# A change to a kernel

A Trainium2 kernel in raw Bass. Each change is traced through the code before it is run; then its result is given, and at the end why.

## The inputs

From the reference program:

~~~python
kernel_name = 'mk_decoder_preln_d1_seqx_r8_de60f3'
~~~

The reference program's inputs, by name, type and shape:

~~~text
x: float32 [8, 128, 256]
ctx_512: float32 [8, 128, 64]
L0_attn_Wq: float32 [256, 2048]
L0_attn_Wk: float32 [256, 2048]
L0_attn_Wv: float32 [256, 2048]
L0_attn_Wo: float32 [2048, 256]
L0_attn_betas: float32 [1, 16, 1, 128]
L0_xattn_Wq: float32 [256, 256]
L0_xattn_Wkv_expand: float32 [512, 64]
L0_xattn_Wout: float32 [256, 256]
L0_ffn_gate_kernel: float32 [256, 8]
L0_ffn_w0_kernel: float32 [8, 256, 512]
L0_ffn_w1_kernel: float32 [8, 256, 512]
L0_ffn_wo_kernel: float32 [8, 512, 256]
~~~

## The kernel

This version passes the check below. Parts that the changes do not touch are left out, as marked.

~~~python
from contextlib import ExitStack
import concourse.bass as bass
from concourse import mybir
# ... lines 4 to 9 stand in the diff
ACT = mybir.ActivationFunctionType
AX = mybir.AxisListType
P = 128
BANK = 512
B, S, D = 8, 128, 256
KD = D // P
H, DK, SEG = 16, 128, 64
L = 64
NE = 8
# ... lines 19 to 21 left out
TOK = HB * S
# ... lines 23 to 28 left out
ATT_SCALE = 1.0 / float(DK) ** 0.5
class Core:
    def __init__(self, nc, ctx):
        self.nc, self.ctx = nc, ctx
        self.psum = ctx.enter_context(nc.psum_tensor("psum", [P, 8 * BANK], F32))
        self.bank = [self.psum[:, i * BANK:(i + 1) * BANK] for i in range(8)]
        self.x_sb = self.sb("x_sb", [P, B, D], F32)
        self.ident = self.sb("ident", [P, P], F32)
        self.ident_b = self.sb("ident_b", [P, P], BF16)
        self.eps = self.sb("eps", [P, 1], F32)
        self.xn = self.sb("xn", [P, B, D], F32)
# ... lines 40 to 43 left out
        self.wq = self.sb("x_wq", [P, KD, D], F32)
        self.wout = self.sb("x_wout", [P, KD, D], F32)
        self.k_t = self.sb("x_k_t", [P, KD, B * S], F32)
# ... lines 47 to 58 stand in the diff
    def sb(self, name, shape, dt, ctx=None):
        return (ctx or self.ctx).enter_context(self.nc.sbuf_tensor(name, shape, dt))
    def sem(self, name):
        return self.ctx.enter_context(self.nc.semaphore(name))
# ... lines 63 to 65 left out
class Head:
    def __init__(self, half, first, loop=None):
        turns = loop if loop is not None else 0
        self.half, self.j, self.looped = half, first % TURN, loop is not None
        self.member, self.slot = self.j % GH, self.j // GH
        self.h = turns * TURN + first
        self.n = turns * TURN + (first + half * H)
        self.pair = turns * (TURN // GH) + (first + half * H) // GH
        self.quad = turns + (first + half * H) // TURN
# ... lines 75 to 81 left out
def head_steps(eng, step):
    for half in range(HALVES):
        step(Head(half, 0))
        with eng.Fori(0, H // TURN - 1) as turn:
            for first in range(1, 1 + TURN):
                step(Head(half, first, turn))
        for h in range(H - 3, H):
            step(Head(half, h))
def attention_phase(c, x, betas_t, wqk, wv, wo, ctx_t, xwq_t, xwkv_t, xwout_t, gate_w):
    nc = c.nc
    phase = ExitStack()
    def sb(name, shape, dt):
        return c.sb(name, shape, dt, phase)
    ctx_in = sb("a_ctx", [L, B, S], F32)
    wkv = sb("a_wkv", [L, 2 * D], F32)
    xt_hi = sb("a_xt_hi", [P, KD, B * S], F32R)
# ... lines 98 to 101 left out
    wo_hi = sb("a_wo_hi", [P, H, D], F32R)
    wo_lo = sb("a_wo_lo", [P, H, D], F32R)
# ... lines 104 to 111 left out
    gate = sb("a_gate", [DK, 2, H], F32)
# ... lines 113 to 130 left out
    q_ps, k_ps = c.bank[0], c.bank[1]
    soft_ps = c.bank[2][:, 0:HB * SEG].rearrange("p (j g t) -> p j g t", j=HP, g=2)
    lin_ps = c.bank[3][:, 0:HP * (SEG + 1)].rearrange("p (j t) -> p j t", j=HP)
    t_ps = c.bank[4][:, :].rearrange("p (j g s) -> p j g s", j=HP, g=4)
    near_ps = c.bank[5][:, :].rearrange("p (b g s) -> p b g s", b=HB, g=2)
    far_ps = c.bank[7][:, 0:HB * SEG].rearrange("p (b s) -> p b s", b=HB)
    v_ps = c.bank[6].rearrange("p (b n) -> p b n", b=2)
    o_ps = [c.bank[7][:, 0:D], c.bank[6][:, 0:D]]
# ... lines 139 to 144 stand in the diff
    att_hi_ready, att_hi_rest, att_lo_ready = sem("att_hi_ready"), sem("att_hi_rest"), sem("att_lo_ready")
    ln_chain, var_ready, std_ready, xn_ready = sem("ln_chain"), sem("var_ready"), sem("std_ready"), sem("xn_ready")
    xt_done, xt_hi_ready, xt_lo_ready = sem("xt_done"), sem("xt_hi_ready"), sem("xt_lo_ready")
# ... lines 148 to 164 left out
    def wo_quarter(q):
        flat = slice(q * (H // 4) * D, (q + 1) * (H // 4) * D)
        hi, lo = (t[:, :, :].rearrange("p h n -> p (h n)")[:, flat] for t in (wo_hi, wo_lo))
        return wo_raw[q // 2][:, (q % 2) * (H // 4) * D:(q % 2 + 1) * (H // 4) * D], hi, lo
# ... lines 169 to 180 left out
    def queries_at(b, seg):
        low = (b + seg) % 2 == 0
        return slice(0, SEG) if low else slice(SEG, 2 * SEG)
# ... lines 184 to 187 left out
    with nc.Block() as block:
        @block.sync
        def _(sp):
            xv = x.rearrange("b s d -> s b d")
            def load_qk(h, slot):
                sp.dma_start(qk_raw[:, slot, :], wqk[bass.ds(h, 1)].rearrange("a p n -> (a p) n")).then_inc(qk_loaded[slot], 16)
            def load_wv(g, slot):
                sp.dma_start(wv_raw[:, slot, :, :], wv[bass.ds(g, 1)].rearrange("a p (k n) -> (a p) k n", k=KD)).then_inc(wv_loaded[slot], 16)
            sp.dma_start(c.x_sb[:, 0:HB, :], xv[:, 0:HB, :]).then_inc(x_loaded[0], 16)
            sp.dma_start(c.x_sb[:, HB:B, :], xv[:, HB:B, :]).then_inc(x_loaded[1], 16)
# ... lines 198 to 204 left out
            sp.dma_start(c.wq[:, :, :], xwq_t.rearrange("(k p) n -> p k n", p=P)).then_inc(cross_loaded, 16)
            sp.dma_start(c.wout[:, :, :], xwout_t.rearrange("(k p) n -> p k n", p=P)).then_inc(cross_loaded, 16)
            sp.dma_start(c.gate[:, :, :], gate_w.rearrange("(k p) e -> p k e", p=P)).then_inc(cross_loaded, 16)
            def step(s):
                if s.follows(2):
                    ahead = s.h + 2 if s.looped else (s.h + 2) % H
                    sp.wait_ge(qk_lo_ready, s.n + 1)
                    load_qk(ahead, s.j % 2)
                if s.member == 0 and s.follows(4):
                    sp.wait_ge(wv_lo_ready, s.pair + 1)
                    load_wv(s.next_pair(2), s.slot)
            head_steps(sp, step)
            sp.wait_ge(cross_loaded, 48)
        @block.gpsimd
        def _(pool):
            pool.dma_start(gate_in[:, :], betas_t).then_inc(gate_loaded, 16)
            pool.memset(c.ident[:, :], 0.0).then_inc(ident_zeroed, 1)
# ... lines 222 to 226 left out
            for m in (c.ident, c.ident_b):
                pool.affine_select(out=m[:, :], in_=m[:, :], compare_op=ALU.not_equal, fill=1.0, base=0,
                                   pattern=[[-1, P]], channel_multiplier=1).then_inc(consts_ready, 1)
            for seg in range(2):
                pool.wait_ge(consts_ready, 3 + seg)
                rows = mask[seg * SEG:(seg + 1) * SEG, :, :].rearrange("p b (c r) -> p b c r", c=H)
                pool.affine_select(out=rows, in_=rows, compare_op=ALU.is_ge, fill=MASKED, base=0,
                                   pattern=[[0, HB], [-1, H], [-H, SEG // H]], channel_multiplier=1).then_inc(consts_ready, 1)
            pool.wait_ge(consts_ready, 5)
            pool.affine_select(out=in_offsets(mixed_b[:, :]), in_=in_offsets(mixed_b[:, :]), compare_op=ALU.not_equal, fill=1.0,
                               base=0, pattern=[[-SEG, 2], [-1, H], [-H, SEG // H]], channel_multiplier=1).then_inc(consts_ready, 1)
            pool.wait_ge(consts_ready, 6)
            def split_qk(n, slot):
                pool.wait_ge(qk_hi_ready, n + 1)
                pool.tensor_tensor(qk_lo[:, slot, :], qk_raw[:, slot, :], qk_hi[:, slot, :], ALU.subtract).then_inc(qk_lo_ready, 1)
            def split_wv(group, slot):
                pool.wait_ge(wv_hi_ready, group + 1)
                pool.tensor_tensor(wv_lo[:, slot, :, :], wv_raw[:, slot, :, :], wv_hi[:, slot, :, :],
                                   ALU.subtract).then_inc(wv_lo_ready, 1)
            def cross_constants(pool):
                consts = c.x_consts
                pool.memset(c.x_mask[:, :, :], 0.0).then_inc(consts, 1)
                pool.memset(c.parity[:, :], 0.0).then_inc(consts, 1)
                pool.wait_ge(consts, 2)
                pool.affine_select(out=c.x_mask[:, :, :], in_=c.x_mask[:, :, :], compare_op=ALU.is_ge, fill=MASKED, base=0,
                                   pattern=[[0, 4], [-1, S]], channel_multiplier=1).then_inc(consts, 1)
                n = 3
                for odd in range(2):
                    col = c.parity[:, odd:odd + 1]
                    for start in range(HD * odd, P, 2 * HD):
                        for base, fill in ((start, CROSS_SCALE), (start + HD, 0.0)):
                            if base < P:
                                pool.wait_ge(consts, n)
                                pool.affine_select(out=col, in_=col, compare_op=ALU.is_gt, fill=fill, base=base,
                                                   pattern=[[0, 1]], channel_multiplier=-1).then_inc(consts, 1)
                                n += 1
                c.n_x_consts = n
            def router_constants(pool):
# ... lines 265 to 281 stand in the diff
            split_qk(1, 1)
            split_wv(1, 1)
            cross_constants(pool)
            router_constants(pool)
            def step(s):
                if quarter_at(s) is not None:
# ... lines 288 to 290 left out
                    pool.tensor_tensor(lo, raw, hi, ALU.subtract).then_inc(wo_lo_ready, 1)
            head_steps(pool, step)
        @block.scalar
        def _(act):
            act.dma_start(wkv[:, :], xwkv_t).then_inc(kv_loaded, 16)
            act.dma_start(ctx_in[:, :, :], ctx_t.rearrange("b l s -> l b s")).then_inc(kv_loaded, 16)
            def std_of(half):
                some = slice(half * HB, (half + 1) * HB)
                act.wait_ge(var_ready, half + 1)
                act.activation(c.std[:, some], c.meanvar[:, some, 1], ACT.Sqrt, bias=c.eps[:, :]).then_inc(std_ready, 1)
# ... lines 301 to 313 left out
            def cross_copy(some):
                for n in some:
# ... lines 316 to 319 left out
                    act.activation(out, c.bank[KV_BANKS[n % 3]][:, :], ACT.Copy).then_inc(kv_copied, 1)
# ... lines 321 to 357 left out
            def split_att(b):
                if b % HB == 0:
                    act.wait_ge(att_ready, (b // HB + 1) * H * 2)
                    rows = slice(0, H)
                else:
                    act.wait_ge(memory_added, (b // HB + 1) * H)
                    rows = slice(0, 2 * H)
                if b >= 2:
                    act.wait_ge(out_done, b - 1)
                act.activation(by_offset(att_hi, b)[:, :, rows, :], att_by_offset(b)[:, :, rows, :], ACT.Copy).then_inc(att_hi_ready, 1)
            def gate_products(h, n):
                act.wait_ge(near_done, n + 1)
                act.activation(att_of(h, 0), near_ps[:, :, 1, :], ACT.Copy, scale=gate[:, 1, bass.ds(h, 1)]).then_inc(att_ready, 1)
                act.wait_ge(far_done, n + 1)
                act.activation(att_of(h, 1), far_ps, ACT.Copy, scale=gate[:, 1, bass.ds(h, 1)]).then_inc(att_ready, 1)
# ... lines 373 to 415 left out
        def _(dve):
            dve.memset(sigma[:, :, :, :], 1.0 / DK).then_inc(fills_ready, 1)
            def statistics(half):
                dve.wait_ge(x_loaded[half], 16)
# ... lines 420 to 426 left out
            def normalise(half):
                some = slice(half * HB, (half + 1) * HB)
                dve.wait_ge(std_ready, half + 1)
                dve.reciprocal(c.rstd[:, some], c.std[:, some]).then_inc(ln_chain, 1)
                dve.wait_ge(ln_chain, 2 * half + 2)
                for b in range(half * HB, (half + 1) * HB):
                    dve.tensor_scalar(c.xn[:, b, :], c.x_sb[:, b, :], c.meanvar[:, b, 0:1], c.rstd[:, b:b + 1],
                                      ALU.subtract, ALU.mult).then_inc(xn_ready, 1)
            def transposed_x(half):
                for k in range(KD):
                    dve.wait_ge(xt_hi_ready, half * KD + k + 1)
                    hi, lo = (in_offsets(t[:, k, half * TOK:(half + 1) * TOK]) for t in (xt_hi, xt_lo))
                    dve.tensor_tensor(lo, in_rows(c.bank[4 + k]), hi, ALU.subtract).then_inc(xt_lo_ready, 1)
            def sigma_of(n):
                dve.wait_ge(expneg_ready, n + 1)
                dve.scalar_tensor_tensor(out=sigma[:, :, :, 0:SEG], in0=linear_in, scalar=1.0, in1=exp_neg[:, :, :, :],
                                         op0=ALU.add, op1=ALU.max).then_inc(sigma_ready, 1)
# ... lines 444 to 449 left out
            dve.tensor_scalar(gate_exp[:, :, :], gate_exp[:, :, :], 1.0, None, ALU.add).then_inc(gate_made, 1)
            dve.wait_ge(gate_made, 1)
            dve.reciprocal(gate[:, :, :], gate_exp[:, :, :]).then_inc(gate_made, 1)
            sigma_of(0)
            transposed_x(1)
            def step(s):
# ... lines 456 to 459 left out
                dve.tensor_reduce(row_max[:, :, :], soft_ps, AX.X, ALU.max).then_inc(max_ready, 1)
                dve.wait_ge(max_ready, s.n + 1)
                dve.tensor_tensor(shifted[:, :, :, :], soft_ps, row_max[:, :, :].unsqueeze(3).to_broadcast([P, HP, 2, SEG]),
                                  ALU.subtract).then_inc(shifted_ready, 1)
# ... lines 464 to 466 left out
                dve.tensor_reduce(sums[:, 0:HB], probs[:, :, :, :].rearrange("p j g t -> p (j g) t"), AX.X,
                                  ALU.add).then_inc(sums_ready, 1)
# ... lines 469 to 476 left out
                dve.tensor_tensor(weights[:, :, 0, :], lin_ps[:, :, 0:SEG],
                                  inv[:, HB:HB + HP].unsqueeze(2).to_broadcast([P, HP, SEG]), ALU.mult).then_inc(weights_ready, 1)
# ... lines 479 to 496 left out
            def split_qk(n, slot):
                dve.wait_ge(qk_hi_ready, n + 1)
                dve.tensor_tensor(qk_lo[:, slot, :], qk_raw[:, slot, :], qk_hi[:, slot, :], ALU.subtract).then_inc(qk_lo_ready, 1)
            def split_wv(group, slot):
                dve.wait_ge(wv_hi_ready, group + 1)
                dve.tensor_tensor(wv_lo[:, slot, :, :], wv_raw[:, slot, :, :], wv_hi[:, slot, :, :],
                                  ALU.subtract).then_inc(wv_lo_ready, 1)
            def add_memory(h, n):
                dve.wait_ge(att_ready, n * 2 + 2)
                out = att_of(h, 1)
                dve.scalar_tensor_tensor(out=out, in0=near_ps[:, :, 0, :], scalar=gate[:, 0, bass.ds(h, 1)],
                                         in1=out, op0=ALU.mult, op1=ALU.add).then_inc(memory_added, 1)
            def split_att(b):
                if b % HB == 0:
                    rows = slice(H, 2 * H)
# ... lines 512 to 514 left out
                    dve.tensor_copy(by_offset(att_hi, b)[:, :, rows, :], att_by_offset(b)[:, :, rows, :]).then_inc(att_hi_rest, 1)
                    dve.wait_ge(att_hi_rest, b // HB + 1)
                dve.wait_ge(att_hi_ready, b + 1)
                dve.tensor_tensor(by_offset(att_lo, b), att_by_offset(b), by_offset(att_hi, b), ALU.subtract).then_inc(att_lo_ready, 1)
            def add_output(b):
                dve.wait_ge(out_done, b + 1)
                rows = c.x_sb[:, b, :]
                dve.tensor_tensor(rows, rows, o_ps[b % 2], ALU.add).then_inc(x_added, 1)
            def normalise_for_cross(batches, n):
# ... lines 524 to 532 left out
                some = slice(batches[0], batches[-1] + 1)
                dve.reciprocal(c.rstd[:, some], c.std[:, some]).then_inc(ln2_chain, 1)
# ... lines 535 to 549 left out
        def _(pe):
# ... lines 551 to 699 left out
NX, HD = 16, 16
# ... lines 701 to 704 left out
PIECES = 2 * NE
CROSS_SCALE = 1.0 / float(HD) ** 0.5
CH = NX // 2
ROWG = 32
def cross_phase(c):
    nc = c.nc
    phase = ExitStack()
    def sb(name, shape, dt):
        return c.sb(name, shape, dt, phase)
    wq, wout, k_t, v_sb, mask, parity, consts = c.wq, c.wout, c.k_t, c.v, c.x_mask, c.parity, c.x_consts
    xn_t = sb("x_xn_t", [P, KD, B * S], F32)
    q_low = sb("x_q_low", [P, 2, B * S], F32)
    v_pad = sb("x_v_pad", [P, 2, NX, ROWG], F32)
    neg_max = sb("x_neg_max", [P, 2, CH], F32)
    probs = sb("x_probs", [P, 2, CH, S], F32)
    probs_t = sb("x_probs_t", [P, 2, CH, S], F32)
    sums = sb("x_sums", [P, 2, KD, 4, 2], F32)
    inv_sums = sb("x_inv_sums", [P, NX], F32)
    inv = sb("x_inv", [P, D], F32)
    inv_t = sb("x_inv_t", [P, KD, S], F32)
    heads_t = sb("x_heads_t", [P, KD, S], F32)
    xn3_t = q_low
    q_sel = [q_low, c.xn[:, :, :].rearrange("p b d -> p (b d)").rearrange("p (o t) -> p o t", o=2)]
    s_ps = [c.psum[:, 2 * i * BANK:2 * (i + 1) * BANK].rearrange("p (h t) -> p h t", h=CH) for i in range(2)]
# ... lines 729 to 735 stand in the diff
    v_zeroed, stats_made = sem("x_v_zeroed"), sem("x_stats_made")
    xt_done, xt_low_ready, xt_high_ready = sem("x_xt_done"), sem("x_xt_low_ready"), sem("x_xt_high_ready")
    q_done, q_low_ready, q_rest_ready, padded = sem("x_q_done"), sem("x_q_low_ready"), sem("x_q_rest_ready"), sem("x_padded")
# ... lines 739 to 744 stand in the diff
    inv_spread, t_first_ready = sem("x_inv_spread"), sem("x_t_first_ready")
    pv_done, inv_ready, heads_ready = sem("x_pv_done"), sem("x_inv_ready"), sem("x_heads_ready")
    it_done, it_ready, y_done, y_added = sem("x_it_done"), sem("x_it_ready"), sem("x_y_done"), sem("x_y_added")
# ... lines 748 to 755 left out
    def q_banks(pair):
        return [c.bank[4 + 2 * (pair % 2) + k][:, 0:2 * S] for k in range(KD)]
    def pair_tokens(pair):
        return slice(2 * pair * S, 2 * (pair + 1) * S)
    with nc.Block() as block:
        @block.sync
        def _(sp):
            sp.wait_ge(q_done, B // 2)
            for n in range(PIECES):
                if n >= 2:
                    sp.wait_ge(w_split, n - 1)
                sp.dma_start(xn_t[:, n % 2, :], c.expert_w[n // 2][:, (n % 2) * PIECE:(n % 2 + 1) * PIECE]).then_inc(w_loaded[n % 2], 16)
        @block.gpsimd
        def _(pool):
            pool.memset(v_pad[:, :, :, :], 0.0).then_inc(v_zeroed, 1)
            pool.wait_ge(v_zeroed, 1)
            def pad_values(b):
# ... lines 773 to 776 left out
                for odd in range(2):
                    first = odd * (ROWG + HD)
                    last = pool.tensor_copy(out[:, :, first:first + HD], values[:, :, odd, :])
# ... lines 780 to 782 left out
            for n in range(PIECES):
# ... lines 784 to 787 left out
                pool.tensor_tensor(c.expert_w_lo[:, cols], xn_t[:, n % 2, :], c.expert_w_hi[:, cols], ALU.subtract).then_inc(w_split, 1)
# ... lines 789 to 791 left out
        def _(act):
            for half in range(HALVES):
                act.wait_ge(xt_done, half * KD + 1)
                act.activation(xn_t[:, 0, half * BANK:(half + 1) * BANK], c.bank[half * KD][:, :], ACT.Copy).then_inc(xt_low_ready, 1)
            act.wait_ge(consts, c.n_x_consts)
# ... lines 797 to 818 left out
            def spread_inverse(b):
                act.wait_ge(inv_ready, b + 1)
                wait_past(act, it_done, b)
                act.activation(inv[:, :].rearrange("p (h d) -> p h d", h=NX),
                               inv_sums[:, :].unsqueeze(2).to_broadcast([P, NX, HD]), ACT.Copy).then_inc(inv_spread, 1)
# ... lines 824 to 831 left out
            def std_of(some, n):
                act.wait_ge(var3_ready, n)
                act.activation(c.std[:, some], c.meanvar[:, some, 1], ACT.Sqrt, bias=c.eps[:, :]).then_inc(std3_ready, 1)
            std_of(slice(0, B - 1), 1)
            for i in range(B // 2):
# ... lines 837 to 839 left out
                act.activation(xn3_t[:, :, 2 * i * S:2 * (i + 1) * S], xt_ps[i], ACT.Copy).then_inc(xt3_ready, 1)
        @block.vector
        def _(dve):
            for half in range(HALVES):
                dve.wait_ge(xt_done, half * KD + 2)
                dve.tensor_copy(xn_t[:, 1, half * BANK:(half + 1) * BANK], c.bank[half * KD + 1][:, :]).then_inc(xt_high_ready, 1)
            dve.wait_ge(consts, c.n_x_consts)
# ... lines 847 to 855 left out
            def maximum(u):
# ... lines 857 to 859 left out
                dve.tensor_reduce(neg_max[:, u % 2, :], s_ps[u % 2], AX.X, ALU.max, negate=True).then_inc(neg_ready, 1)
# ... lines 861 to 884 left out
            def normalise(b):
# ... lines 886 to 890 left out
                dve.tensor_tensor(heads_t[:, :, :], ht_ps, inv_t[:, :, :], ALU.mult).then_inc(heads_ready, 1)
            def add_output(b):
                dve.wait_ge(y_done, b + 1)
                rows = c.x_sb[:, b, :]
                dve.tensor_tensor(rows, rows, y_ps, ALU.add).then_inc(y_added, 1)
                dve.wait_ge(y_added, b + 1)
                dve.bn_stats(c.stats[:, b, :], rows).then_inc(stats_made, 1)
# ... lines 898 to 906 left out
            def layernorm(b):
                dve.tensor_scalar(c.xn[:, b, :], c.x_sb[:, b, :], c.meanvar[:, b, 0:1], c.rstd[:, b:b + 1],
                                  ALU.subtract, ALU.mult).then_inc(xn3_ready, 1)
# ... lines 910 to 918 left out
                layernorm(b)
            dve.wait_ge(std3_ready, 2)
# ... lines 921 to 928 stand in the diff
                half, k = i // 2, i % 2
                for b in range(HB):
                    last = pe.transpose(c.bank[i][:, b * S:(b + 1) * S], c.xn[:, half * HB + b, k * P:(k + 1) * P], c.ident[:, :])
# ... lines 932 to 943 left out
            def scores(b, ch):
# ... lines 945 to 950 left out
                for r in range(2):
                    pe.matmul(c.bank[2 * ch + r][:, :], c.ident_b[:, :], mask[:, :, :], start=True, stop=False,
                              skip_group_check=True)
                for place, group, k, odd in across_groups(ch):
                    rows = slice(group * ROWG, (group + 1) * ROWG)
                    at = slice(b * S, (b + 1) * S)
                    last = pe.matmul(s_ps[ch][:, place, :], q_sel[k][rows, odd, at], k_t[rows, k, at],
# ... lines 958 to 980 left out
            def transpose_inverse(b):
                pe.wait_ge(inv_spread, b + 1)
                wait_past(pe, y_added, b)
                for k in range(KD):
                    last = pe.transpose(it_ps[:, k, :], inv[:, k * P:(k + 1) * P], c.ident[:, :])
# ... lines 986 to 993 left out
            pe.wait_ge(consts, c.n_x_consts)
# ... lines 995 to 1014 left out
            def transpose_xn(i):
                pe.wait_ge(xn3_ready, 2 * i + 2)
                for b in range(2):
                    for k in range(KD):
                        last = pe.transpose(xt_ps[i][:, k, b * S:(b + 1) * S], c.xn[:, 2 * i + b, k * P:(k + 1) * P], c.ident[:, :])
                last.then_inc(xt3_done, 1)
            def choose(i):
# ... lines 1022 to 1050 stand in the diff
    diff = sb("e_diff", [P, B], F32)
    ratio = sb("e_ratio", [P, B], F32)
    share = sb("e_share", [P, TOPK, B], F32)
    n_over = sb("e_n_over", [P, NE, NE], F32)
    n_tiles = sb("e_n_tiles", [P, NE], F32)
    end_tile = sb("e_end_tile", [P, NE], F32)
    base = sb("e_base", [P, NE], F32)
# ... lines 1058 to 1072 stand in the diff
    owner_f = sb("e_owner_f", [1, TILES], F32)
    owner = sb("e_owner", [1, 2, TILES], I32)
    x_rows, y_rows = c.wq, c.wout
# ... lines 1076 to 1080 left out
    silu, inner = (xn[:, i * HB:(i + 1) * HB, :].rearrange("p b d -> p (b d)").rearrange("p (a m) -> p a m", a=2) for i in range(2))
    inner_hi = sb("e_inner_hi", [P, 2, KM, P], F32R)
    inner_lo = sb("e_inner_lo", [P, 2, KM, P], F32R)
    picked = [c.v, c.k_t[:, :, :].rearrange("p k n -> p (k n)").rearrange("p (b d) -> p b d", b=B)]
    x_ps = c.bank[0][:, 0:KD * P].rearrange("p (k t) -> p k t", k=KD)
    t_ps = c.bank[1].rearrange("p (m t) -> p m t", m=KM)
# ... lines 1087 to 1093 stand in the diff
    xn_stored, hot_ready, inverted = sem("e_xn_stored"), sem("e_hot_ready"), sem("e_inverted")
    tokens_known, picks_known, owner_known = sem("e_tokens_known"), sem("e_picks_known"), sem("e_owner_known")
    x_loaded = [sem(f"e_x_loaded{i}") for i in range(2)]
# ... lines 1097 to 1104 left out
    def tiles(eng, step):
        for slot in range(2):
            step(slot, slot, 0, TILES - 1 - slot)
        with eng.Fori(1, (TILES - 3) // 2) as pair:
            for slot in range(2):
                step(pair * 2 + slot, slot, pair, None)
        for tile in range(TILES - 3, TILES):
# ... lines 1112 to 1122 stand in the diff
                sp.dma_start(wo_raw[:, slot, :], c.expert_wo[bass.ds(owned_by, 1)].rearrange("e p n -> (e p) n")).then_inc(wo_loaded[slot], 16)
            def step(tile, slot, pair, left):
# ... lines 1125 to 1130 stand in the diff
            for slot in range(2):
                sp.wait_ge(y_stored[slot], 16 * ((TILES + 1 - slot) // 2))
            for b in range(B):
                sp.dma_start(picked[0][:, b, :], picks[0, :, b, :]).then_inc(gathered[b], 16)
            for b in range(0, B, 2):
                sp.wait_ge(mixed, TOPK * b + 3)
                sp.dma_start(out[b], c.x_sb[:, b, :]).then_inc(out_stored, 16)
# ... lines 1138 to 1144 stand in the diff
                pool.indirect_dma_start(out=x_rows[:, slot, :], out_offset=None, in_=xn_dram,
                                        in_offset=bass.IndirectOffsetOnAxis(ap=token_row[:, tile:tile + 1], axis=0)
                                        ).then_inc(x_loaded[slot], 16)
            def store(tile):
                slot = tile % 2
                pool.wait_ge(y_ready, tile + 1)
                pool.indirect_dma_start(out=picks_dram, out_offset=bass.IndirectOffsetOnAxis(ap=pick_row[:, tile:tile + 1], axis=0),
# ... lines 1152 to 1154 left out
            pool.wait_ge(picks_known, 1)
            for tile in range(TILES):
                if tile + 2 < TILES:
# ... lines 1158 to 1161 left out
            store(TILES - 1)
        @block.scalar
        def _(act):
# ... lines 1165 to 1170 left out
                act.wait_ge(wo_loaded[slot], pair * 16 + 16)
                wait_past(act, y_done, tile - 1)
                act.activation(wo_hi[:, slot, :], wo_raw[:, slot, :], ACT.Copy).then_inc(wo_hi_ready, 1)
# ... lines 1174 to 1180 stand in the diff
            silu_of(0, 0)
            def step(tile, slot, pair, left):
                act.wait_ge(t_done, tile + 1)
# ... lines 1184 to 1191 left out
            for slot in range(2):
                act.wait_ge(y_stored[slot], 16 * ((TILES + 1 - slot) // 2))
            for b in range(B):
                act.dma_start(picked[1][:, b, :], picks[1, :, b, :]).then_inc(gathered[b], 16)
            for b in range(1, B, 2):
                act.wait_ge(mixed, TOPK * (b - 1) + 4)
                act.dma_start(out[b], c.x_sb[:, b, :]).then_inc(out_stored, 16)
        @block.vector
        def _(dve):
            n_route = [0]
            def chained(instruction):
# ... lines 1203 to 1217 stand in the diff
            for k in range(TOPK):
                last = dve.tensor_tensor(chosen[:, k, :, :], ids, chosen_id[:, :, k].unsqueeze(2).to_broadcast([P, B, NE]), ALU.is_equal)
            chained(last)
            dve.tensor_tensor(either[:, 0:B, :], chosen[:, 0, :, :], chosen[:, 1, :, :], ALU.add).then_inc(either_ready, 1)
            dve.wait_ge(ratio_ready, 1)
            chained(dve.tensor_scalar(share[:, 1, :], ratio[:, :], 1.0, None, ALU.add))
            chained(dve.reciprocal(share[:, 0, :], share[:, 1, :]))
            chained(dve.tensor_tensor(share[:, 1, :], share[:, 0, :], ratio[:, :], ALU.mult))
            dve.wait_ge(counts_done, 1)
            chained(dve.tensor_tensor(n_over[:, :, :], rank_ps[:, B, :].unsqueeze(2).to_broadcast([P, NE, NE]),
                                      tile_start[:, 0:NE].unsqueeze(1).to_broadcast([P, NE, NE]), ALU.is_gt))
# ... lines 1229 to 1254 stand in the diff
            chained(dve.tensor_scalar(owner_f[:, :], owner_f[:, :], float(NE - 1), None, ALU.min))
# ... lines 1256 to 1268 stand in the diff
            def gated(tile, slot):
                dve.wait_ge(h_done, tile * 2 + 2)
                dve.wait_ge(silu_ready, tile + 1)
                dve.tensor_tensor(inner[:, slot, :], h_ps[slot][1], silu[:, slot, :], ALU.mult).then_inc(inner_ready, 1)
            def x_rest(tile, slot):
                dve.wait_ge(x_ready, tile + 1)
                dve.tensor_tensor(x_lo[:, slot, :, :], x_ps, x_hi[:, slot, :, :], ALU.subtract).then_inc(x_lo_ready, 1)
# ... lines 1276 to 1282 stand in the diff
            gated(0, 0)
            def step(tile, slot, pair, left):
                dve.wait_ge(t_ready, tile + 1)
                dve.tensor_tensor(inner_lo[:, slot, :, :], t_ps, inner_hi[:, slot, :, :], ALU.subtract).then_inc(t_lo_ready, 1)
# ... lines 1287 to 1296 left out
            for b in range(0, B, 2):
                for k in range(TOPK):
                    for i in range(2):
                        if k == 0:
                            dve.wait_ge(gathered[b + i], 16 * TOPK)
                        else:
                            dve.wait_ge(mixed, TOPK * b + i + 1)
                        dve.scalar_tensor_tensor(out=c.x_sb[:, b + i, :], in0=picked[k][:, b + i, :], scalar=share[:, k, b + i:b + i + 1],
# ... lines 1305 to 1311 stand in the diff
                last = pe.matmul(rank_ps[:, b + 1:B + 1, :], ones[:, :], either[:, b:b + 1, :].to_broadcast([P, B - b, NE]),
                                 start=False, stop=b == B - 1, skip_group_check=True)
            last.then_inc(counts_done, 1)
# ... lines 1315 to 1321 stand in the diff
            def columns(tile, slot, pair, first):
                pe.wait_ge(x_loaded[slot], pair * 16 + 16)
                if not first:
                    pe.wait_ge(x_lo_ready, tile)
                for k in range(KD):
                    last = pe.transpose(x_ps[:, k, :], x_rows[:, slot, k * P:(k + 1) * P], c.ident[:, :])
# ... lines 1328 to 1337 left out
            def transpose_inner(tile, slot):
                pe.wait_ge(inner_ready, tile + 1)
                wait_past(pe, t_lo_ready, tile)
                for m in range(KM):
                    last = pe.transpose(t_ps[:, m, :], inner[:, slot, m * P:(m + 1) * P], c.ident[:, :])
                last.then_inc(t_done, 1)
            def reduce(tile, slot, pair):
# ... lines 1345 to 1347 left out
                for m in range(KM):
                    for wo in (wo_hi, wo_lo):
                        pe.matmul(y_ps[slot], inner_hi[:, slot, m, :], wo[:, slot, m * D:(m + 1) * D],
                                  start=m == 0 and wo is wo_hi, stop=False)
                pe.wait_ge(t_lo_ready, tile + 1)
                for m in range(KM):
                    last = pe.matmul(y_ps[slot], inner_lo[:, slot, m, :], wo_hi[:, slot, m * D:(m + 1) * D],
# ... lines 1355 to 1363 stand in the diff
                expand(0, 0, i, at)
            columns(1, 1, 0, False)
# ... lines 1366 to 1373 left out
                    expand(tile + 1, 1 - slot, 1, at_next)
                reduce(tile, slot, pair)
# ... lines 1376 to 1383 stand in the diff
        c.expert_w_hi = c.sb("expert_w_hi", [P, NE * EW], F32R)
        c.expert_w_lo = c.sb("expert_w_lo", [P, NE * EW], F32R)
        c.expert_w, c.expert_wo = expert_w, expert_wo
        cross_phase(c)
        expert_phase(c, xn_dram, picks_dram, out)
def kernel(x, ctx_512, L0_attn_Wq, L0_attn_Wk, L0_attn_Wv, L0_attn_Wo, L0_attn_betas, L0_xattn_Wq, L0_xattn_Wkv_expand,
# ... lines 1390 to 1395 left out
    def rows(w):
# ... lines 1397 to 1403 left out
    arrays = {
        "x": laid(x),
        "betas_t": laid(np.asarray(L0_attn_betas).reshape(H, DK).T),
        "wqk": laid(np.concatenate([rows(by_head(L0_attn_Wq, 1)), rows(by_head(L0_attn_Wk, 1))], axis=-1)),
        "wv": laid(rows(by_head(L0_attn_Wv, GH)[[*range(NG), 0]])),
        "wo": laid(np.asarray(L0_attn_Wo).reshape(H, DK, D)),
# ... lines 1410 to 1414 left out
        "expert_w": laid(np.concatenate([rows(L0_ffn_w0_kernel), rows(L0_ffn_w1_kernel)], axis=-1)),
        "expert_wo": laid(rows(L0_ffn_wo_kernel)),
    }
    nc = bacc.Bacc("TRN2", target_bir_lowering=False, num_devices=1)
    args = [nc.dram_tensor(f"in_{name}", a.shape, mybir.dt.from_np(a.dtype), kind="ExternalInput").ap() for name, a in arrays.items()]
    out = nc.dram_tensor("out_0", (B, S, D), F32, kind="ExternalOutput").ap()
# ... lines 1421 to 1423 left out
~~~

## The check

Each version is built for the chip and then run in the instruction-level simulator with its race detector on. The run must end, and the outputs must be finite and agree with the reference within bounds. A version can fail by a data race, a semaphore race, a deadlock, NaN or inf, wrong values, a read of memory that it has not written, or a refusal by the build. The simulator fills memory that was never written with NaN and refuses most reads of bytes that still belong to an earlier tile.

## Change 1, to the kernel above

~~~diff
--- before.py
+++ after.py
@@ -4,6 +4,7 @@
 F32 = mybir.dt.float32
 F32R = mybir.dt.float32r
 BF16 = mybir.dt.bfloat16
+F16 = mybir.dt.float16
 I32 = mybir.dt.int32
 U32 = mybir.dt.uint32
 ALU = mybir.AluOpType
@@ -47,12 +48,14 @@
         self.v = self.sb("x_v", [P, B, D], F32)
         self.gate = self.sb("e_gate", [P, KD, NE], F32)
         self.logits = self.sb("e_logits", [P, B, NE], F32)
+        self.top = self.sb("e_top", [P, B, NE], F32)
+        self.top_idx = self.sb("e_top_idx", [P, B, NE], U32)
         self.x_mask = self.sb("x_mask", [P, 4, S], BF16)
         self.parity = self.sb("x_parity", [P, 2], F32)
-        self.iota_i = self.sb("e_iota_i", [P, P + 1], I32)
         self.iota = self.sb("e_iota", [P, P + 1], F32)
         self.tile_start = self.sb("e_tile_start", [P, TILES + 1], F32)
         self.spare_row = self.sb("e_spare_row", [P, TILES], F32)
+        self.pick_no = self.sb("e_pick_no", [P, PICKS], F32)
         self.ones = self.sb("e_ones", [P, P], BF16)
         self.before = self.sb("e_before", [P, P], BF16)
         self.x_consts, self.e_consts = self.sem("x_consts"), self.sem("e_consts")
@@ -139,6 +142,7 @@
     sem = c.sem
     x_loaded = [sem(f"x_loaded{i}") for i in range(HALVES)]
     gate_loaded, gate_exped, gate_made = (sem(f"gate_{s}") for s in ("loaded", "exped", "made"))
+    iota_i = sb("e_iota_i", [P, P + 1], I32)
     ident_zeroed, consts_ready, fills_ready = sem("ident_zeroed"), sem("consts_ready"), sem("fills_ready")
     table_ready = sem("table_ready")
     wo_hi_ready, wo_lo_ready = sem("wo_hi_ready"), sem("wo_lo_ready")
@@ -265,17 +269,19 @@
                 consts = c.e_consts
                 pool.memset(c.ones[:, :], 1.0).then_inc(consts, 1)
                 pool.memset(c.before[:, :], 1.0).then_inc(consts, 1)
-                pool.iota(c.iota_i[:, 0:P], pattern=[[1, P]], base=0, channel_multiplier=0).then_inc(consts, 1)
+                pool.iota(iota_i[:, 0:P], pattern=[[1, P]], base=0, channel_multiplier=0).then_inc(consts, 1)
                 pool.wait_ge(consts, 3)
-                pool.iota(c.iota_i[:, P:P + 1], pattern=[[0, 1]], base=0, channel_multiplier=1).then_inc(consts, 1)
+                pool.iota(iota_i[:, P:P + 1], pattern=[[0, 1]], base=0, channel_multiplier=1).then_inc(consts, 1)
                 pool.affine_select(out=c.before[:, :], in_=c.before[:, :], compare_op=ALU.is_gt, fill=0.0, base=0,
                                    pattern=[[1, P]], channel_multiplier=-1).then_inc(consts, 1)
                 pool.wait_ge(consts, 5)
-                pool.tensor_copy(c.iota[:, :], c.iota_i[:, :]).then_inc(consts, 1)
+                pool.tensor_copy(c.iota[:, :], iota_i[:, :]).then_inc(consts, 1)
                 pool.wait_ge(consts, 6)
                 pool.tensor_scalar(c.tile_start[:, :], c.iota[:, 0:TILES + 1], float(P), None, ALU.mult).then_inc(consts, 1)
                 pool.wait_ge(consts, 7)
-                pool.tensor_scalar(c.spare_row[:, :], c.tile_start[:, 0:TILES], c.iota[:, P:P + 1], float(PICKS * P),
+                pool.tensor_scalar(c.spare_row[:, :], c.tile_start[:, 0:TILES], c.iota[:, P:P + 1], float(PICKS * P + 1),
+                                   ALU.add, ALU.add).then_inc(consts, 1)
+                pool.tensor_scalar(c.pick_no[:, :], c.tile_start[:, 0:PICKS], c.iota[:, P:P + 1], 1.0,
                                    ALU.add, ALU.add).then_inc(consts, 1)
             split_qk(0, 0)
             split_wv(0, 0)
@@ -729,7 +735,7 @@
     t_ps = c.psum[:, 4 * BANK:6 * BANK].rearrange("p (h t) -> p h t", h=CH)
     ht_ps = c.bank[6][:, 0:KD * S].rearrange("p (k s) -> p k s", k=KD)
     xt_ps = [c.bank[i][:, :].rearrange("p (k t) -> p k t", k=KD) for i in range(B // 2)]
-    logit_ps = c.bank[4][:, 0:B * NE].rearrange("p (b e) -> p b e", b=B)
+    logit_ps = [c.bank[4 + (i > 1) + (i > 2)][:, 0:B * NE].rearrange("p (b e) -> p b e", b=B) for i in range(B // 2)]
     it_ps = c.bank[7][:, 0:KD * S].rearrange("p (k s) -> p k s", k=KD)
     y_ps = c.bank[7][:, KD * S:KD * S + D]
     sem = c.sem
@@ -739,6 +745,7 @@
     s_done, neg_ready = sem("x_s_done"), sem("x_neg_ready")
     probs_ready, t_done, t_ready = sem("x_probs_ready"), sem("x_t_done"), sem("x_t_ready")
     var3_ready, std3_ready, ln3_chain, xn3_ready = sem("e_var_ready"), sem("e_std_ready"), sem("e_ln_chain"), sem("e_xn_ready")
+    top_chain = sem("e_top_chain")
     xt3_done, xt3_ready, logits_done = sem("e_xt_done"), sem("e_xt_ready"), sem("e_logits_done")
     w_loaded = [sem(f"e_w_loaded{i}") for i in range(2)]
     w_hi_ready, w_split = sem("e_w_hi_ready"), sem("e_w_split")
@@ -921,8 +928,19 @@
             dve.reciprocal(c.rstd[:, B - 1:B], c.std[:, B - 1:B]).then_inc(ln3_chain, 1)
             dve.wait_ge(ln3_chain, 2)
             layernorm(B - 1)
-            dve.wait_ge(logits_done, 1)
-            dve.tensor_copy(c.logits[:, :, :], logit_ps)
+            def rank_experts(first, some):
+                dve.wait_ge(logits_done, some.stop // 2)
+                dve.tensor_copy(c.logits[:, some, :], logit_ps[some.stop // 2 - 1][:, some, :]).then_inc(top_chain, 1)
+                dve.wait_ge(top_chain, 2 * first + 1)
+                for b in range(some.start, some.stop):
+                    last = dve.max(c.top[:, b, :], c.logits[:, b, :])
+                last.then_inc(top_chain, 1)
+                dve.wait_ge(top_chain, 2 * first + 2)
+                for b in range(some.start, some.stop):
+                    dve.max_index(c.top_idx[:, b, :], c.top[:, b, :], c.logits[:, b, :])
+            rank_experts(0, slice(0, 4))
+            rank_experts(1, slice(4, 6))
+            rank_experts(2, slice(6, 8))
         @block.tensor
         def _(pe):
             for i in range(4):
@@ -1022,29 +1040,32 @@
                 pe.wait_ge(xt3_ready, i + 1)
                 for b in range(2 * i, 2 * i + 2):
                     for k in range(KD):
-                        last = pe.matmul(logit_ps[:, b, :], xn3_t[:, k, b * S:(b + 1) * S], c.gate[:, k, :],
+                        last = pe.matmul(logit_ps[i][:, b, :], xn3_t[:, k, b * S:(b + 1) * S], c.gate[:, k, :],
                                          start=k == 0, stop=k == KD - 1)
-                return last
+                last.then_inc(logits_done, 1)
             for i in range(B // 2):
                 transpose_xn(i)
                 if i > 0:
                     choose(i - 1)
-            choose(B // 2 - 1).then_inc(logits_done, 1)
+                if i == 1:
+                    for _ in range(6):
+                        pe.matmul(c.bank[6][:, :], c.ident[:, :], c.x_sb[:, 0:2, :], start=True, stop=True)
+            choose(B // 2 - 1)
     phase.close()
 TOPK = 2
 PICKS = TOPK * B
 TILES = (TOPK * B * S + NE * (P - 1)) // P
 EW, OW = NE_WIDTH, KM * D
+TO_TILES = float(3 * P * 2 ** 22)
 def expert_phase(c, xn_dram, picks_dram, out):
     nc = c.nc
     phase = ExitStack()
     def sb(name, shape, dt):
         return c.sb(name, shape, dt, phase)
-    xn, logits = c.xn, c.logits
+    xn = c.xn
     iota, tile_start, spare_row, ones, before, consts = c.iota, c.tile_start, c.spare_row, c.ones, c.before, c.e_consts
     ones_f = sb("e_ones_f", [P, NE], F32)
-    top = sb("e_top", [P, B, NE], F32)
-    top_idx = sb("e_top_idx", [P, B, NE], U32)
+    top, top_idx, pick_no = c.top, c.top_idx, c.pick_no
     chosen_id = sb("e_chosen_id", [P, B, TOPK], F32)
     chosen = sb("e_chosen", [P, TOPK, B, NE], F32)
     either = sb("e_either", [P, B + 1, NE], BF16)
@@ -1058,15 +1079,13 @@
     place = sb("e_place", [P, B, NE], F32)
     place_k = sb("e_place_k", [P, TOPK, B, NE], F32)
     row_f = sb("e_row_f", [P, TOPK, B], F32)
-    reached = c.v[:, :, :].rearrange("p b d -> p (b d)")[:, 0:PICKS * (TILES + 1)].rearrange("p (n t) -> p n t", n=PICKS)
-    in_tile = sb("e_in_tile", [P, PICKS, 3, TILES], BF16)
+    reached = c.v[:, :, :].rearrange("p b d -> p (b d)")[:, 0:PICKS * TILES].rearrange("p (n t) -> p n t", n=PICKS)
+    in_tile = sb("e_in_tile", [P, PICKS, TILES], F16)
     tile_of = sb("e_tile_of", [P, PICKS], F32)
     at_row = sb("e_at_row", [P, PICKS], F32)
-    row_hot = sb("e_row_hot", [P, PICKS, P], BF16)
+    row_hot = sb("e_row_hot", [P, PICKS, P], F16)
     pick = sb("e_pick", [P, TILES], F32)
-    wrap = sb("e_wrap", [P, TILES], F32)
     spare = sb("e_spare", [P, TILES], F32)
-    token_f = sb("e_token_f", [P, TILES], F32)
     token_row = sb("e_token_row", [P, TILES], U32)
     pick_row = sb("e_pick_row", [P, TILES], U32)
     ended = sb("e_ended", [1, TILES, NE], F32)
@@ -1087,7 +1106,7 @@
     y_ps = [c.bank[2][:, 0:D], c.bank[3][:, 0:D]]
     h_ps = [(c.bank[4], c.bank[5]), (c.bank[6], c.bank[7])]
     rank_ps = c.bank[1][:, 0:(B + 1) * NE].rearrange("p (b e) -> p b e", b=B + 1)
-    invert_ps = c.bank[2][:, 0:3 * TILES].rearrange("p (q t) -> p q t", q=3)
+    invert_ps = c.bank[2][:, 0:TILES]
     sem = c.sem
     route, diff_ready, ratio_ready = sem("e_route"), sem("e_diff_ready"), sem("e_ratio_ready")
     either_ready, counts_done = sem("e_either_ready"), sem("e_counts_done")
@@ -1112,11 +1131,13 @@
             step(tile, tile % 2, tile // 2, TILES - 1 - tile)
     def more(left, n):
         return left is None or left >= n
-    picks = picks_dram[0:PICKS * P, :].rearrange("(k b p) d -> k p b d", k=TOPK, b=B)
+    picks = picks_dram[1:1 + PICKS * P, :].rearrange("(k b p) d -> k p b d", k=TOPK, b=B)
     with nc.Block() as block:
         @block.sync
         def _(sp):
-            sp.dma_start(xn_dram.rearrange("(b p) d -> p b d", p=P), xn[:, :, :]).then_inc(xn_stored, 16)
+            sp.dma_start(xn_dram[0:1, :], xn[0:1, 0, :]).then_inc(xn_stored, 16)
+            for k in range(TOPK):
+                sp.dma_start(xn_dram[1 + k * B * P:1 + (k + 1) * B * P, :].rearrange("(b p) d -> p b d", p=P), xn[:, :, :]).then_inc(xn_stored, 16)
             sp.wait_ge(owner_known, 1)
             def load_wo(tile, slot):
                 owned_by = sp.value_load(owner[0:1, 1, bass.ds(tile, 1)], min_val=0, max_val=NE - 1)
@@ -1125,6 +1146,7 @@
                 if more(left, 2):
                     sp.wait_ge(wo_lo_ready, tile + 1)
                     load_wo(tile + 2, slot)
+            sp.wait_ge(x_loaded[0], 16)
             load_wo(0, 0)
             load_wo(1, 1)
             tiles(sp, step)
@@ -1138,7 +1160,7 @@
             sp.wait_ge(out_stored, 16 * B)
         @block.gpsimd
         def _(pool):
-            pool.wait_ge(xn_stored, 16)
+            pool.wait_ge(xn_stored, 48)
             pool.wait_ge(tokens_known, 1)
             def load(tile):
                 slot = tile % 2
@@ -1174,7 +1196,7 @@
             def silu_of(tile, slot):
                 act.wait_ge(h_done, tile * 2 + 1)
                 act.activation(silu[:, slot, :], h_ps[slot][0], ACT.Silu).then_inc(silu_ready, 1)
-            act.wait_ge(xn_stored, 16)
+            act.wait_ge(xn_stored, 48)
             columns(0, 0)
             columns(1, 1)
             split_wo(0, 0, 0)
@@ -1203,15 +1225,9 @@
                 n_route[0] += 1
                 instruction.then_inc(route, 1)
                 dve.wait_ge(route, n_route[0])
-            dve.wait_ge(consts, 8)
+            dve.wait_ge(consts, 9)
             dve.memset(ones_f[:, :], 1.0)
             dve.memset(either[:, B, :], 0.0)
-            for b in range(B):
-                last = dve.max(top[:, b, :], logits[:, b, :])
-            chained(last)
-            for b in range(B):
-                last = dve.max_index(top_idx[:, b, :], top[:, b, :], logits[:, b, :])
-            chained(last)
             dve.tensor_tensor(diff[:, :], top[:, :, 1], top[:, :, 0], ALU.subtract).then_inc(diff_ready, 1)
             chained(dve.tensor_copy(chosen_id[:, :, :], top_idx[:, :, 0:TOPK]))
             ids = iota[:, 0:NE].unsqueeze(1).to_broadcast([P, B, NE])
@@ -1229,26 +1245,25 @@
             chained(dve.tensor_reduce(n_tiles[:, :], n_over[:, :, :], AX.X, ALU.add))
             chained(dve.tensor_tensor_scan(end_tile[:, :], ones_f[:, :], n_tiles[:, :], 0.0, ALU.mult, ALU.add))
             chained(dve.tensor_tensor(base[:, :], end_tile[:, :], n_tiles[:, :], ALU.subtract))
-            chained(dve.tensor_scalar(base[:, :], base[:, :], float(P), None, ALU.mult))
-            chained(dve.tensor_tensor(place[:, :, :], rank_ps[:, 0:B, :], base[:, :].unsqueeze(1).to_broadcast([P, B, NE]), ALU.add))
+            chained(dve.scalar_tensor_tensor(out=place[:, :, :], in0=base[:, :].unsqueeze(1).to_broadcast([P, B, NE]), scalar=float(P),
+                                             in1=rank_ps[:, 0:B, :], op0=ALU.mult, op1=ALU.add))
             for k in range(TOPK):
                 last = dve.tensor_tensor(place_k[:, k, :, :], chosen[:, k, :, :], place[:, :, :], ALU.mult)
             chained(last)
             chained(dve.tensor_reduce(row_f[:, :, :], place_k[:, :, :, :], AX.X, ALU.add))
             rows = row_f[:, :, :].rearrange("p k b -> p (k b)")
-            chained(dve.tensor_tensor(reached[:, :, :], rows.unsqueeze(2).to_broadcast([P, PICKS, TILES + 1]),
-                                      tile_start[:, :].unsqueeze(1).to_broadcast([P, PICKS, TILES + 1]), ALU.is_ge))
-            chained(dve.tensor_reduce(tile_of[:, :], reached[:, :, 1:TILES + 1], AX.X, ALU.add))
-            chained(dve.scalar_tensor_tensor(out=at_row[:, :], in0=tile_of[:, :], scalar=-float(P), in1=rows,
-                                             op0=ALU.mult, op1=ALU.add))
-            chained(dve.tensor_tensor(in_tile[:, :, 2, :], reached[:, :, 0:TILES], reached[:, :, 1:TILES + 1], ALU.subtract))
-            dve.tensor_scalar(in_tile[:, :, 0, :], in_tile[:, :, 2, :], iota[:, P:P + 1], None, ALU.mult)
-            dve.tensor_tensor(in_tile[:, :, 1, :], in_tile[:, :, 2, :], iota[:, 0:PICKS].unsqueeze(2).to_broadcast([P, PICKS, TILES]),
-                              ALU.mult)
+            chained(dve.tensor_scalar(tile_of[:, :], rows, 0.5 - P / 2, TO_TILES, ALU.add, ALU.add))
+            chained(dve.tensor_scalar(tile_of[:, :], tile_of[:, :], -TO_TILES, None, ALU.add))
+            chained(dve.tensor_tensor(at_row[:, :], rows, tile_of[:, :], ALU.subtract))
+            chained(dve.tensor_tensor(reached[:, :, :], tile_of[:, :].unsqueeze(2).to_broadcast([P, PICKS, TILES]),
+                                      tile_start[:, 0:TILES].unsqueeze(1).to_broadcast([P, PICKS, TILES]), ALU.is_equal))
+            dve.tensor_tensor(in_tile[:, :, :], reached[:, :, :], pick_no[:, :].unsqueeze(2).to_broadcast([P, PICKS, TILES]), ALU.mult)
             for k in range(TOPK):
                 some = slice(k * B, (k + 1) * B)
                 dve.tensor_tensor(row_hot[:, some, :], iota[:, 0:P].unsqueeze(1).to_broadcast([P, B, P]),
                                   at_row[:, some].unsqueeze(2).to_broadcast([P, B, P]), ALU.is_equal).then_inc(hot_ready, 1)
+            dve.wait_ge(inverted, 1)
+            dve.tensor_copy(token_row[:, :], invert_ps).then_inc(tokens_known, 1)
             chained(dve.tensor_tensor(ended[:, :, :], end_tile[0:1, :].unsqueeze(1).to_broadcast([1, TILES, NE]),
                                       iota[0:1, 0:TILES].unsqueeze(2).to_broadcast([1, TILES, NE]), ALU.is_le))
             chained(dve.tensor_reduce(owner_f[:, :], ended[:, :, :], AX.X, ALU.add))
@@ -1256,13 +1271,8 @@
             dve.tensor_copy(owner[:, 1, :], owner_f[:, :])
             chained(dve.tensor_scalar(owner_f[:, :], owner_f[:, :], float(EW), None, ALU.mult))
             dve.tensor_copy(owner[:, 0, :], owner_f[:, :]).then_inc(owner_known, 1)
-            dve.wait_ge(inverted, 1)
-            chained(dve.tensor_scalar(wrap[:, :], invert_ps[:, 1, :], float(B), -float(B * S), ALU.is_ge, ALU.mult))
-            chained(dve.tensor_scalar(pick[:, :], invert_ps[:, 1, :], float(P), None, ALU.mult))
-            chained(dve.tensor_tensor(pick[:, :], pick[:, :], invert_ps[:, 0, :], ALU.add))
-            chained(dve.tensor_tensor(token_f[:, :], pick[:, :], wrap[:, :], ALU.add))
-            dve.tensor_copy(token_row[:, :], token_f[:, :]).then_inc(tokens_known, 1)
-            chained(dve.tensor_scalar(spare[:, :], invert_ps[:, 2, :], -1.0, 1.0, ALU.mult, ALU.add))
+            chained(dve.tensor_copy(pick[:, :], invert_ps))
+            chained(dve.tensor_scalar(spare[:, :], pick[:, :], 0.0, None, ALU.is_equal))
             chained(dve.tensor_tensor(spare[:, :], spare[:, :], spare_row[:, :], ALU.mult))
             chained(dve.tensor_tensor(spare[:, :], spare[:, :], pick[:, :], ALU.add))
             dve.tensor_copy(pick_row[:, :], spare[:, :]).then_inc(picks_known, 1)
@@ -1276,7 +1286,7 @@
             def wo_rest(tile, slot):
                 dve.wait_ge(wo_hi_ready, tile + 1)
                 dve.tensor_tensor(wo_lo[:, slot, :], wo_raw[:, slot, :], wo_hi[:, slot, :], ALU.subtract).then_inc(wo_lo_ready, 1)
-            dve.wait_ge(xn_stored, 16)
+            dve.wait_ge(xn_stored, 48)
             x_rest(0, 0)
             x_rest(1, 1)
             wo_rest(0, 0)
@@ -1305,7 +1315,7 @@
                                                  in1=c.x_sb[:, b + i, :], op0=ALU.mult, op1=ALU.add).then_inc(mixed, 1)
         @block.tensor
         def _(pe):
-            pe.wait_ge(consts, 8)
+            pe.wait_ge(consts, 9)
             pe.wait_ge(either_ready, 1)
             pe.matmul(rank_ps, before[:, :], either[:, :, :], start=True, stop=False, skip_group_check=True)
             for b in range(B):
@@ -1315,7 +1325,7 @@
             for n in range(PICKS):
                 if n % B == 0:
                     pe.wait_ge(hot_ready, n // B + 1)
-                last = pe.matmul(invert_ps, row_hot[:, n, :], in_tile[:, n, :, :], start=n == 0, stop=n == PICKS - 1)
+                last = pe.matmul(invert_ps, row_hot[:, n, :], in_tile[:, n, :], start=n == 0, stop=n == PICKS - 1)
             last.then_inc(inverted, 1)
             def expert_of(tile):
                 return pe.value_load(owner[0:1, 0, bass.ds(tile, 1)], min_val=0, max_val=(NE - 1) * EW)
@@ -1355,9 +1365,9 @@
                                      start=False, stop=m == KM - 1)
                 last.then_inc(y_done, 1)
             pe.wait_ge(owner_known, 1)
-            for _ in range(4):
+            pe.wait_ge(picks_known, 1)
+            for _ in range(5):
                 pe.matmul(c.bank[7][:, :], c.ident[:, :], c.x_sb[:, 0:2, :], start=True, stop=True)
-            pe.wait_ge(picks_known, 1)
             columns(0, 0, 0, True)
             at = expert_of(0)
             for i in range(2):
@@ -1376,8 +1386,8 @@
             tiles(pe, step)
     phase.close()
 def decoder_layer(nc, x, betas_t, wqk, wv, wo, ctx_t, xwq_t, xwkv_t, xwout_t, gate_w, expert_w, expert_wo, out):
-    xn_dram = nc.dram_tensor("xn_dram", (B * S, D), F32, kind="Internal").ap()
-    picks_dram = nc.dram_tensor("picks_dram", ((PICKS + TILES) * P, D), F32, kind="Internal").ap()
+    xn_dram = nc.dram_tensor("xn_dram", (1 + PICKS * P, D), F32, kind="Internal").ap()
+    picks_dram = nc.dram_tensor("picks_dram", (1 + (PICKS + TILES) * P, D), F32, kind="Internal").ap()
     with ExitStack() as ctx:
         c = Core(nc, ctx)
         attention_phase(c, x, betas_t, wqk, wv, wo, ctx_t, xwq_t, xwkv_t, xwout_t, gate_w)
~~~

### Trace

1. Hunks in order.
- F16 is named. `c.top`, `c.top_idx` and `c.pick_no` join Core; `iota_i` moves to the attention phase.
- Pool constants: `spare_row` base is up by 1, and `pick_no` makes a ninth increment of `consts`.
- Cross phase: `logit_ps` becomes four views over banks 4, 4, 5, 6; `top_chain` is new; ranking moves here; `logits_done` counts per `choose`; six filler matmuls write bank 6.
- Expert phase: `in_tile`/`row_hot` are F16, `invert_ps` is [P, TILES], the tile arithmetic is rewritten, `xn_dram` holds 1+PICKS*P rows, `picks_dram` shifts by one row, `xn_stored` goes to 48, and sp waits on `x_loaded[0]`.
- DVE order: `token_row` comes before the owner chain. PE waits `picks_known` before five fillers.

2. Constants. TILES = (2048+1016)//128 = 23 and PICKS = 16. Pool `consts`: ones 1, before 2, iota 3, wait 3; iota 4, select 5, wait 5; copy 6, wait 6; `tile_start` 7, wait 7; `spare_row` and `pick_no` give 8 and 9. The printed consumers wait 9, so both are covered. `pick_no` reads `tile_start[:, 0:16]` and `iota[:, P:P+1]`, both complete at 7. Its value is 128n + p + 1, from 1 to 2048. It uses one tensor, one pointer scalar and one immediate, all in SBUF, which Pool can reach.

3. Does `iota_i` outlive its users? It is written and read only inside `router_constants`, which the attention block's Pool runs; the last read increments to 6, well before the phase closes. Attention gains 576 bytes net (256+256+64). The total cannot be formed from the printed lines, and the growth is small.

4. Logit banks. `4 + (i > 1) + (i > 2)` gives i=0: 4, i=1: 4, i=2: 5, i=3: 6. `rank_experts(0, slice(0,4))` waits `logits_done` 2 and reads `logit_ps[1]`, bank 4, columns of b 0..3. These were written by i=0 and i=1, whose views are the same. The second call waits 3 and reads `logit_ps[2]`, bank 5; the third waits 4 and reads `logit_ps[3]`, bank 6. While DVE reads bank 4, PE is writing bank 5 or 6, or transposing into banks 0 to 3. Each reader therefore has its bank alone.

5. Does `start` in bank 4 wipe an open group? Each b runs k=0 then k=1 before the next b begins, so every group is closed when the next start clears the bits; data stays.

6. `top_chain`: copy 1, wait 1; four `max`, the last increments to 2, wait 2; four `max_index`. Second call: `2*1+1` = 3, then 4. Third: 5, then 6. Only the last `max` increments; the VectorE queue is strict FIFO by the Trainium skill's PSUM page, so earlier ones are behind that increment. The last `max_index` calls increment nothing. Their first reader is `chosen_id` in the next block, past the Block end, with `consts`, memsets and `diff` between them on the same engine. Each row has 8 elements, which fills the 8 maxima.

7. Is a wait cycle made? `rank_experts(0)` comes after `layernorm(B - 1)`, so `xn3_ready` is 8 by then. PE's `transpose_xn(2)` needs 6 and `choose(1)` needs `xt3_ready` 2 from ACT, whose loop does not depend on the ranking. The four increments arrive; no cycle.

8. Fillers on bank 6. They run at i == 1 after `choose(0)`. Bank 6 was `ht_ps`, read by DVE in `normalise(b)`. Layernorm of batches 0 to 3 may be ready before the last batch is finished. However, this loop is the last thing in PE's stream: the output product of batch 7 must come earlier and needs `heads_t`, which `normalise` writes when it reads `ht_ps`. The wait itself is in lines left out, but without it `heads_t` itself would be read unordered. The operand `c.x_sb[:, 0:2, :]` was last written by `add_output` of 0 and 1, before their layernorms; `transpose_xn(1)` waits 4. Bank 6 is then overwritten by `choose(3)` on the same queue with start, in issue order. This closes.

9. Bank 5 for `choose(2)`: it was the upper half of `t_ps`, whose copies to `probs_t` feed the PV products of the last batch, earlier in PE's stream. The operand dependence orders it likewise.

10. Tile arithmetic. TO_TILES = 3·2^29, inside [2^30, 2^31), where fp32 spacing is 128. For rows = 128t + r the first add gives 128t + r − 63.5, exactly; r − 63.5 lies in ±63.5, under half of 128, so the second add rounds to TO_TILES + 128t with no tie. r=0 gives −63.5 and r=127 gives +63.5: both reach 128t. Rounding only at the store gives the same. Subtracting leaves `tile_of` = 128t. `at_row` = r. `reached` compares 128t with `tile_start[0:23]`, one hit. Each step is chained.

11. `place` now multiplies by P in one operation: in0 is an SBUF broadcast, in1 is `rank_ps` in PSUM, so just one PSUM tensor input, which the skill's PSUM page permits. `base` is left in tiles and no printed later line reads it.

12. F16 exactness: 2048 = 2^11 is representable and integers below it too. The stationary is 0/1; each place has one pick or none, so the fp32 sum is exact. `invert_ps` is [128, 23], matching `row_hot[:, n, :]` [128,128] against `in_tile[:, n, :]` [128,23]. `in_tile` carries no increment, but `row_hot` follows it in the FIFO and increments `hot_ready`, which PE awaits.

13. Row indices. `token_row` = 0 for empty places, else 1 + 128n + p. `xn_dram` row 1+kBP+bP+p holds xn[p,b], n = kB+b: a match; row 0 is written from `xn[0:1, 0, :]`. Maximum 2048 of 2049 rows. `spare` is 1 where the pick is 0; `spare_row` spans 2049 to 2049+22·128+127 = 4992, and `picks_dram` has 1+39·128 = 4993 rows. The gather view `[1:2049]` agrees. Every row read is written.

14. `xn_stored`: three DMAs × 16 = 48, and Pool, ACT and DVE wait the full 48; the DMA page warns only about intermediate counts. This also guards `silu`/`inner`, which alias `xn`.

15. sp waits `x_loaded[0]` 16. Pool's `load(0)` needs 48, already issued by sp, and `tokens_known`, from DVE after `inverted`. PE reaches `inverted` on `either_ready` and `hot_ready` alone. DVE's early wait on `inverted` needs nothing that follows it. No cycle; a later load can only raise the count.

16. Does PE overwrite bank 2 (`y_ps[0]`) while DVE reads `invert_ps`? Both reads precede `picks_known` on DVE, and PE waits that before the fillers. Bank 7 fillers meet no reader there.

17. Weighing: no fault found. The riskiest access is the six filler matmuls on bank 6, closed by their place after the last batch's output product, with `pe.wait_ge(xn3_ready, 2 * i + 2)` for the operand. Unseen lines and the attention space total leave a small doubt. The forecast is that the check will be passed.

Verdict before the run: it passes the check (chance of passing: 91 in 100).

### Result

The version passed the check.

## Why change 1 passed

A near version produced NaN or inf:

~~~text
NonfiniteError: picks_dram has 3584 nan elements, 10.9375%
~~~

From that version to this one:

~~~diff
--- before.py
+++ after.py
@@ -1057,5 +1057,5 @@
 TILES = (TOPK * B * S + NE * (P - 1)) // P
 EW, OW = NE_WIDTH, KM * D
-TO_TILES = float(P * 2 ** 23)
+TO_TILES = float(3 * P * 2 ** 22)
 def expert_phase(c, xn_dram, picks_dram, out):
     nc = c.nc
~~~

The easiest place to break was the rounding that turns a row into its tile: `chained(dve.tensor_scalar(tile_of[:, :], rows, 0.5 - P / 2, TO_TILES, ALU.add, ALU.add))`. It needs fp32 spacing of exactly 128 on both sides of the constant. `float(3 * P * 2 ** 22)` is 3·2^29, well inside [2^30, 2^31), so every row 128t + r gives `TO_TILES` + 128t.

The near version's `float(P * 2 ** 23)` is 2^30, a binade edge. Below it the spacing is 64. Tile 0 rows with r = 0 to 31 add −63.5 to −32.5, round to −64, and make `tile_of` −64. No entry of `tile_start` equals that, so `reached` and `in_tile` are zero and these picks are never scattered to `picks_dram`. Rows 32 to 63 still round to 0.

The message's 3584 elements are 14 rows of 256, and 10.9375% makes the whole 32768, that is 128 rows. Likely this is one `picks[0, :, b, :]` gather, holding 14 of the up to 32 lost rows. The rule is fp32 rounding applied to the code's constant; the Trainium skill states that VectorE computes in fp32.

The trace in hindsight. Step 10 decided it: it put 3·2^29 inside [2^30, 2^31), took spacing 128, and tested r = 0 and r = 127 without a tie. No step that the forecast rests on is false; the "alone" of step 15 is, since PE also waits `pe.wait_ge(consts, 9)`, a count that Pool reaches in the attention phase, so no cycle follows. Recounted: 23 tiles, 576 added bytes, `spare_row` up to 4992 of 4993 rows, three stores making 48. Steps 8 and 9 rested on left-out lines for the earlier uses of banks 6 and 5, and step 3 on an unformed space total; the pass settles these for the build and the simulator only. The same-engine order of step 6 on a chip is not run.

To carry over. When a change rounds by adding a large fp32 constant, check the spacing on both sides of that constant over the whole signed range of the addend; a power of two has half the spacing below it.
